# A change to a kernel

A Trainium2 kernel in raw Bass for eight cores. Each change is traced through the code before it is run; then its result is given, and at the end why.

## The inputs

From the reference program:

~~~python
kernel_name = 'mk_seq_preln_d1_jaxref_1024_cff915'
def setup_inputs(seed: int = 0):
    np.random.seed(seed)
    _w = jnp.asarray
    def _L0_attn_setup():
        import jax, jax.numpy as jnp
        import numpy as np
        B_SZ, T, D_MODEL, N_STATE = (4, 4096, 1024, 256)
        D_FF = (int(8 / 3 * D_MODEL) + 7) // 8 * 8
        EPS = 1e-06
        def _rmsnorm(x, w):
            rms = jnp.sqrt(jnp.mean(x * x, axis=-1, keepdims=True) + EPS)
            return x / rms * w
        key = jax.random.key(seed)
        ks = jax.random.split(key, 8)
        return {'x': jax.random.normal(ks[0], (B_SZ, T, D_MODEL), dtype=jnp.float32), 'log_lambda': jax.random.normal(ks[1], (N_STATE,), dtype=jnp.float32) * 0.5 + 3.0, 'B_w': jax.random.normal(ks[2], (N_STATE, D_MODEL), dtype=jnp.float32) / np.sqrt(D_MODEL), 'C_w': jax.random.normal(ks[3], (D_MODEL, N_STATE), dtype=jnp.float32) / np.sqrt(N_STATE), 'D_skip': jnp.zeros((D_MODEL,), dtype=jnp.float32), 'ssm_norm_w': jnp.ones((D_MODEL,), dtype=jnp.float32), 'ffn_norm_w': jnp.ones((D_MODEL,), dtype=jnp.float32), 'w1': jax.random.normal(ks[4], (D_FF, D_MODEL), dtype=jnp.float32) / np.sqrt(D_MODEL), 'w2': jax.random.normal(ks[5], (D_MODEL, D_FF), dtype=jnp.float32) / np.sqrt(D_FF), 'w3': jax.random.normal(ks[6], (D_FF, D_MODEL), dtype=jnp.float32) / np.sqrt(D_MODEL)}
    _L0_attn_in = _L0_attn_setup()
    def _L0_ffn_setup():
        import jax, jax.numpy as jnp
        import numpy as np
        EPS = 1e-05
        def rmsnorm(x):
            return x * jax.lax.rsqrt(jnp.mean(x * x, axis=-1, keepdims=True) + EPS)
        def act_quant(x):
            scale = 127.0 / jnp.clip(jnp.max(jnp.abs(x), axis=-1, keepdims=True), 1e-05)
            q = jnp.clip(jnp.round(x * scale), -128.0, 127.0) / scale
            return x + jax.lax.stop_gradient(q - x)
        def weight_quant(w):
            scale = 1.0 / jnp.clip(jnp.mean(jnp.abs(w)), 1e-05)
            q = jnp.clip(jnp.round(w * scale), -1.0, 1.0) / scale
            return w + jax.lax.stop_gradient(q - w)
        def bitlinear(x, w, b):
            xq = act_quant(rmsnorm(x))
            wq = weight_quant(w)
            return jnp.einsum('bsd,fd->bsf', xq, wq) + b
        key = jax.random.key(seed)
        k0, k1, k2 = jax.random.split(key, 3)
        B, S, D, F = (2, 8192, 1024, 4096)
        x = jax.random.normal(k0, (B, S, D), dtype=jnp.float32)
        w1 = jax.random.normal(k1, (F, D), dtype=jnp.float32) * (1.0 / np.sqrt(D))
        b1 = jnp.zeros((F,), dtype=jnp.float32)
        w2 = jax.random.normal(k2, (D, F), dtype=jnp.float32) * (1.0 / np.sqrt(F))
        b2 = jnp.zeros((D,), dtype=jnp.float32)
        return {'x': x, 'w1': w1, 'b1': b1, 'w2': w2, 'b2': b2}
    _L0_ffn_in = _L0_ffn_setup()
    _d = {
        "L0_attn_x": _L0_attn_in["x"],
        "L0_attn_log_lambda": _L0_attn_in["log_lambda"],
        "L0_attn_B_w": _L0_attn_in["B_w"],
        "L0_attn_C_w": _L0_attn_in["C_w"],
        "L0_attn_D_skip": _L0_attn_in["D_skip"],
        "L0_attn_ssm_norm_w": _L0_attn_in["ssm_norm_w"],
        "L0_attn_ffn_norm_w": _L0_attn_in["ffn_norm_w"],
        "L0_attn_w1": _L0_attn_in["w1"],
        "L0_attn_w2": _L0_attn_in["w2"],
        "L0_attn_w3": _L0_attn_in["w3"],
        "L0_ffn_w1": _L0_ffn_in["w1"],
        "L0_ffn_b1": _L0_ffn_in["b1"],
        "L0_ffn_w2": _L0_ffn_in["w2"],
        "L0_ffn_b2": _L0_ffn_in["b2"],
    }
    _x0 = _d["L0_attn_x"]
    _d["L0_attn_x"] = jax.random.normal(jax.random.fold_in(jax.random.key(seed), 1), (8, 4096, 1024), dtype=_x0.dtype)
    del _x0
    return _d
~~~

## The kernel

This version passes the check below. Parts that the changes do not touch are left out, as marked.

~~~python
import contextlib
import numpy as np
import concourse.bass as bass
import concourse.mybir as mybir
from concourse.bass_utils import run_bass_kernel_spmd
F32 = mybir.dt.float32
BF16 = mybir.dt.bfloat16
FP16 = mybir.dt.float16
FP8 = mybir.dt.float8e4
AF = mybir.ActivationFunctionType
ALU = mybir.AluOpType
AX = mybir.AxisListType
D = 1024
NST = 256
F1 = 2736
F2 = 4096
NC = D // 128
NF = 22
FSL = [(i * 128, min(128, F1 - i * 128)) for i in range(NF)]
GROUPS = [(0, 6), (6, 12), (12, 18), (18, 22)]
EPS_LN = 1e-5
EPS_S = 1e-6
EPS_BL = 1e-5
MAGIC = 12582912.0
HALF = 1536.0
PIECES = [(0, c * 128, j * 512) for c in range(8) for j in range(8)]
PIECES += [(1, c * 128, j * 512) for c in range(32) for j in range(2)]
NPC = len(PIECES)
NTQ = 2
class Waits:
    def __init__(self, e):
        self.e = e
        self.passed = {}
    def wait_ge(self, sem, value):
        if value > self.passed.get(sem.name, 0):
            self.passed[sem.name] = value
            self.e.wait_ge(sem, value)
def build(T=4096):
    TT = 256
    NT = T // TT
    NB = T // 128
    nc = bass.Bass("TRN2", target_bir_lowering=False)
    def dram(name, shape, dt, kind):
        return nc.dram_tensor(name, shape, dt, kind=kind)
# ... lines 45 to 59 left out
    out = dram("out", [T, D], F32, "ExternalOutput").ap()
    xqh = dram("xqh", [T, D], BF16, "Internal").ap()
    xoh = dram("xoh", [T, D], F32, "Internal").ap()
    f1h = dram("f1h", [D, F2], FP8, "Internal").ap()
    f2h = dram("f2h", [F2, D], FP8, "Internal").ap()
    FT = (f1T, f2T)
    FH = (f1h, f2h)
    rearr = lambda ap: ap.rearrange("(c p) t -> p c t", p=128)
    brow = lambda t, n: bass.AP(t, 0, [[0, 128], [1, n]])
    rows = lambda ap, k: ap[k * 128:(k + 1) * 128, :]
    es = contextlib.ExitStack()
    sem = lambda name: es.enter_context(nc.semaphore(name))
    sbA = lambda st, name, shape, dt: st.enter_context(nc.sbuf_tensor(name, shape, dt))
    psA = lambda name, shape: es.enter_context(nc.psum_tensor(name, shape, F32))
    IA = sbA(es, "IA", [128, NB], F32)
    SW = sbA(es, "SW", [128, 2], F32)
    NEGH = sbA(es, "NEGH", [128, 2], F32)
    NEG1 = sbA(es, "NEG1", [128, 1], F32)
    s1 = contextlib.ExitStack()
    w1sb = sbA(s1, "w1sb", [128, NC, F1], BF16)
    w3sb = sbA(s1, "w3sb", [128, NC, F1], BF16)
    ZT = sbA(s1, "ZT", [128, NC, TT], BF16)
    UT = sbA(s1, "UT", [128, NC, TT], BF16)
    bwsb = sbA(s1, "bwsb", [128, NC, NST], BF16)
    cwsb = sbA(s1, "cwsb", [128, 2, D], BF16)
    U = sbA(s1, "U", [128, D], BF16)
    Z = [sbA(s1, "Z%d" % b, [128, D], BF16) for b in range(2)]
    BUS = sbA(s1, "BUS", [128, 2, TT], F32)
    HSB = sbA(s1, "HSB", [128, 2, TT], BF16)
    GS = [sbA(s1, "GS%d" % i, [128, TT], BF16) for i in range(3)]
    GV = sbA(s1, "GV", [128, NF, TT], BF16)
    w2sb = sbA(s1, "w2sb", [128, NF, D], BF16)
    X = sbA(s1, "X", [128, 4, D], F32)
    Tb = [sbA(s1, "T%d" % b, [128, D], F32) for b in range(2)]
    Q = sbA(s1, "Q", [128, D], BF16)
    DP = sbA(s1, "DP", [128, D], F32)
    FNW = sbA(s1, "FNW", [128, D], F32)
    TQ = [sbA(s1, "TQ%d" % i, [128, 512], F32) for i in range(NTQ)]
    TM = sbA(s1, "TM", [128, 512], FP8)
    TO = [sbA(s1, "TO%d" % i, [128, 512], FP8) for i in range(2)]
    SUMS = sbA(s1, "SUMS", [128, NPC], F32)
    SM = sbA(s1, "SM", [128, 112], F32)
    spare = iter(range(0, 112, 2))
    def small(n):
        at = [next(spare) for _ in range((n + 1) // 2)][0]
        return SM[:, at:at + n]
    SUM2 = small(2)
    TH = small(4).rearrange("p (a b) -> p a b", a=2)
    LLS = small(2)
    SNWC = small(NC)
    STATE = small(2)
    STA, STE = [[small(12) for b in range(2)] for _ in range(2)]
    MVA, AR, AA, MVE = [[small(2) for b in range(2)] for _ in range(4)]
    NMA, MS, R3, NME, RE, MXE, GE = [[small(1) for b in range(2)] for _ in range(7)]
    ONES = TQ[0]
    s1.close()
    s2 = contextlib.ExitStack()
    f1q = sbA(s2, "f1q", [128, NC, F2], FP8)
# ... lines 118 to 120 left out
    XQT = [sbA(s2, "XQT%d" % i, [128, NC, 128], BF16) for i in range(3)]
    PRE = [sbA(s2, "PRE%d" % i, [128, 512], F32) for i in range(3)]
    SQJ = sbA(s2, "SQJ", [128, 512], BF16)
    MX8 = sbA(s2, "MX8", [128, 8], F32)
    MS8 = sbA(s2, "MS8", [128, 8], F32)
    SC = [sbA(s2, "SC%d" % i, [128, 1], F32) for i in range(2)]
    MR = sbA(s2, "MR", [128, 2], F32)
    R2 = sbA(s2, "R2", [128, 1], F32)
    G2 = sbA(s2, "G2", [128, 1], F32)
    IV = [sbA(s2, "IV%d" % i, [128, 1], F32) for i in range(2)]
    HQ = sbA(s2, "HQ", [128, F2], BF16)
    H = [sbA(s2, "H%d" % i, [128, F2], FP16) for i in range(2)]
    HQT = [sbA(s2, "HQT%d" % i, [128, F2 // 128, 128], BF16) for i in range(2)]
    XO = [sbA(s2, "XO%d" % i, [128, D], F32) for i in range(3)]
# ... lines 135 to 142 left out
    d_wg = [sem("d_wg%d" % g) for g in range(4)]
    d_w2 = [sem("d_w2%d" % h) for h in range(2)]
    d_x = [sem("d_x%d" % s) for s in range(4)]
    d_ut = sem("d_ut")
    d_zt = sem("d_zt")
    d_xo = [sem("d_xo%d" % s) for s in range(4)]
    d_xq = sem("d_xq")
    d_tq = [sem("d_tq%d" % i) for i in range(NTQ)]
    d_ts = [sem("d_ts%d" % i) for i in range(2)]
    a_set = sem("a_set")
    v_set = sem("v_set")
    g_set = sem("g_set")
    v_as = sem("v_as")
    v_w1, v_w2, v_w3, v_xr, v_z = [sem("v_" + k) for k in ("w1", "w2", "w3", "xr", "z")]
    v_sc = sem("v_sc")
# ... lines 158 to 163 left out
    v_tm = sem("v_tm")
    v_tn = sem("v_tn")
    v_th = sem("v_th")
    a_u, a_hs, a_si, a_sq, a_v, a_abs = [sem("a_" + k) for k in
                                         ("u", "hs", "si", "sq", "v", "abs")]
    p_bu, p_y, p_val, p_o, p_th = [sem("p_" + k) for k in
                                           ("bu", "y", "val", "o", "th")]
    g_a, g_r3, g_e1, g_e2 = [sem("g_" + k) for k in ("a", "r3", "e1", "e2")]
# ... lines 172 to 181 left out
    a_h, a_hsq = sem("a_h"), sem("a_hsq")
    g_sc, g_c = sem("g_sc"), sem("g_c")
    NG = NF
    slot = lambda t, b: 2 * (t % 2) + b
    P1 = {t: range(32 * (t - 1), 32 * t) for t in range(1, 5)}
    P2 = {t: range(13 * (t - 5), min(13 * (t - 4), NPC)) for t in range(5, 15)}
    def piece(ap, i):
        _, r, c = PIECES[i]
        return ap[r:r + 128, c:c + 512]
    def sync_prog(e):
        q = Waits(e)
        def load_x(t, b):
            s = slot(t, b)
            if t >= 2:
                k = 2 * (t - 2) + b
                q.wait_ge(d_xo[s], 16 * (t // 2))
                q.wait_ge(v_es, 3 * (k + 1))
                q.wait_ge(a_v, k + 1)
            elif t == 1:
                q.wait_ge(a_set, NC)
            e.dma_start(out=X[:, s, :], in_=rows(x, 2 * t + b)).then_inc(d_x[s], 16)
        def store_xo(t, b):
            s = slot(t, b)
            q.wait_ge(v_ev, 2 * t + b + 1)
            e.dma_start(out=rows(xoh, 2 * t + b), in_=X[:, s, :]).then_inc(d_xo[s], 16)
        def store_xq(t, b):
            q.wait_ge(v_q, 2 * t + b + 1)
            e.dma_start(out=rows(xqh, 2 * t + b), in_=Q[:]).then_inc(d_xq, 16)
        def turn_u(t, b):
            q.wait_ge(a_u, 2 * t + b + 1)
            if t:
                q.wait_ge(p_bu, t)
            e.dma_start_transpose(out=UT[:, :, b * 128:(b + 1) * 128], in_=U[:]).then_inc(d_ut, 16)
        def turn_z(t, b):
            q.wait_ge(v_z, 2 * t + b + 1)
            if t:
                q.wait_ge(p_val, NG * t)
            e.dma_start_transpose(out=ZT[:, :, b * 128:(b + 1) * 128],
                                  in_=Z[b][:]).then_inc(d_zt, 16)
        for b in range(2):
            load_x(0, b)
        e.dma_start(out=X[:, 2:4, :], in_=rearr(bwT)).then_inc(d_bw, 16)
        for dst, src in ((SNWC[:], snwc), (LLS[:], ll), (DP[:], brow(dsk, D)),
                         (Tb[0][:], brow(snw, D)), (FNW[:], brow(fnw, D))):
            e.dma_start(out=dst, in_=src).then_inc(d_small, 16)
        for b in range(2):
# ... lines 228 to 230 left out
        for b in range(2):
            turn_z(0, b)
        for t in range(NT):
            for b in range(2):
                if t:
                    store_xo(t - 1, b)
                if t and t + 1 < NT:
                    load_x(t + 1, b)
            for b in range(2):
                if t:
                    store_xq(t - 1, b)
            if t == NT - 1:
                q.wait_ge(p_val, NG * NT)
                q.wait_ge(d_ts[0], 16 * (NPC // 2))
                q.wait_ge(d_ts[1], 16 * (NPC // 2))
                for g in range(8):
                    e.dma_start(out=f1q[:, :, g * 512:(g + 1) * 512],
                                in_=rearr(f1h)[:, :, g * 512:(g + 1) * 512]).then_inc(d_f1[g], 16)
            if t + 1 < NT:
                for b in range(2):
                    turn_u(t + 1, b)
                for b in range(2):
                    turn_z(t + 1, b)
        def turn_xq(i):
            q.wait_ge(d_xq, 16 * (i + 1))
            if i >= 3:
                q.wait_ge(p_m6, 8 * (i - 2))
            e.dma_start_transpose(out=XQT[i % 3][:], in_=rows(xqh, i)).then_inc(d_xqt[i % 3], 16)
        def load_xo(i):
            q.wait_ge(d_xo[i % 4], 16 * (i // 4 + 1))
            if i >= 3:
                q.wait_ge(d_out[i % 3], 16 * (i // 3))
            e.dma_start(out=XO[i % 3][:], in_=rows(xoh, i)).then_inc(d_x2[i % 3], 16)
        def turn_hq(i):
            q.wait_ge(v_hq, i + 1)
            if i >= 2:
                q.wait_ge(p_m7, 2 * (i - 1))
            e.dma_start_transpose(out=HQT[i % 2][:], in_=HQ[:]).then_inc(d_hqt, 16)
        def store_out(i):
            q.wait_ge(v_fin, 2 * (i + 1))
            e.dma_start(out=rows(out, i), in_=XO[i % 3][:]).then_inc(d_out[i % 3], 16)
        for i in range(2):
            turn_xq(i)
        e.dma_start(out=B1T[:], in_=brow(b1d, F2)).then_inc(d_b, 16)
        e.dma_start(out=B2T[:], in_=brow(b2d, D)).then_inc(d_b, 16)
        for b in range(2):
            store_xo(NT - 1, b)
        for g in range(4):
            e.dma_start(out=f2q[:, 8 * g:8 * (g + 1), :],
# ... lines 280 to 285 left out
        for b in range(2):
            store_xq(NT - 1, b)
        turn_hq(0)
        for i in range(NB):
# ... lines 290 to 298 left out
    def pool_prog(e):
        q = Waits(e)
        def group(g):
            f0, f1 = GROUPS[g]
            c0, c1 = f0 * 128, min(f1 * 128, F1)
            for w, wT in ((w1sb, w1T), (w3sb, w3T)):
                e.dma_start(out=w[:, :, c0:c1], in_=rearr(wT)[:, :, c0:c1]).then_inc(d_wg[g], 16)
        def stats_a(t, b):
# ... lines 307 to 319 left out
            q.wait_ge(g_a, 4 * k + 3)
            e.tensor_scalar(out=NMA[b][:], in0=MVA[b][:, 0:1], scalar1=AA[b][:, 0:1],
                            scalar2=-1.0, op0=ALU.mult, op1=ALU.mult).then_inc(g_a, 1)
        def stats_z(t, b):
            k = 2 * t + b
            q.wait_ge(a_sq, k + 1)
            if t:
                q.wait_ge(v_z, k - 1)
                q.wait_ge(g_r3, 2 * (k - 1))
            e.tensor_scalar(out=MS[b][:], in0=MS[b][:], scalar1=1.0, scalar2=EPS_S,
                            op0=ALU.mult, op1=ALU.add).then_inc(g_r3, 1)
            q.wait_ge(g_r3, 2 * k + 1)
            e.tensor_tensor(out=R3[b][:], in0=MS[b][:], in1=NEGH[:, 0:1],
                            op=ALU.pow).then_inc(g_r3, 1)
        def stats_e(t, b):
            k = 2 * t + b
            q.wait_ge(v_es, 3 * (k + 1))
            if t:
                q.wait_ge(a_v, k - 1)
                q.wait_ge(g_e2, 4 * (k - 1))
            e.tensor_scalar(out=NME[b][:], in0=MVE[b][:, 0:1], scalar1=-1.0, scalar2=0.0,
                            op0=ALU.mult, op1=ALU.add).then_inc(g_e1, 1)
            e.tensor_scalar(out=RE[b][:], in0=MVE[b][:, 1:2], scalar1=1.0 + EPS_BL,
                            scalar2=EPS_BL * EPS_LN, op0=ALU.mult, op1=ALU.add).then_inc(g_e1, 1)
            q.wait_ge(g_e1, 3 * k + 2)
            e.tensor_tensor(out=RE[b][:], in0=RE[b][:], in1=NEGH[:, 0:1],
                            op=ALU.pow).then_inc(g_e1, 1)
        def scale_e(t, b):
            k = 2 * t + b
            q.wait_ge(v_mx, k + 1)
            q.wait_ge(g_e1, 3 * (k + 1))
            if t:
                q.wait_ge(v_q1, k - 1)
            e.tensor_scalar(out=MXE[b][:], in0=MXE[b][:], scalar1=RE[b][:], scalar2=1e-5,
                            op0=ALU.mult, op1=ALU.max).then_inc(g_e2, 1)
            q.wait_ge(g_e2, 4 * k + 1)
            e.tensor_scalar(out=IA[:, k:k + 1], in0=MXE[b][:], scalar1=1.0 / 127.0, scalar2=0.0,
                            op0=ALU.mult, op1=ALU.add).then_inc(g_e2, 1)
            q.wait_ge(g_set, 3)
            e.tensor_tensor(out=GE[b][:], in0=MXE[b][:], in1=NEG1[:], op=ALU.pow).then_inc(g_e2, 1)
            q.wait_ge(g_e2, 4 * k + 3)
            e.tensor_scalar(out=GE[b][:], in0=GE[b][:], scalar1=RE[b][:], scalar2=127.0,
                            op0=ALU.mult, op1=ALU.mult).then_inc(g_e2, 1)
        def load_1(i):
            if i >= NTQ:
                q.wait_ge(a_abs, i - NTQ + 1)
            e.dma_start(out=TQ[i % NTQ][:], in_=piece(FT[PIECES[i][0]], i)).then_inc(
                d_tq[i % NTQ], 16)
        def load_2(i):
            if i >= NTQ:
                q.wait_ge(v_tn, i - NTQ + 1)
            else:
                q.wait_ge(p_th, 1)
            n = NPC + i
            e.dma_start(out=TQ[n % NTQ][:], in_=piece(FT[PIECES[i][0]], i)).then_inc(
                d_tq[n % NTQ], 16)
        def store_2(i):
            q.wait_ge(v_tn, i + 1)
            e.dma_start(out=piece(FH[PIECES[i][0]], i), in_=TO[i % 2][:]).then_inc(d_ts[i % 2], 16)
        e.memset(NEGH[:], -0.5).then_inc(g_set, 1)
        e.memset(SUMS[:], 0.0).then_inc(g_set, 1)
        e.memset(NEG1[:], -1.0).then_inc(g_set, 1)
# ... lines 382 to 392 left out
            stats_z(0, b)
        for h in range(2):
            e.dma_start(out=w2sb[:, 11 * h:11 * (h + 1), :],
                        in_=rearr(w2T)[:, 11 * h:11 * (h + 1), :]).then_inc(d_w2[h], 16)
        def pieces(t, n):
            for _ in range(n):
                if t in P1 and nxt[0] < P1[t].stop:
                    load_1(nxt[0])
                    nxt[0] += 1
                elif t in P2 and nxt[1] < P2[t].stop:
                    if nxt[1] >= NTQ:
                        store_2(nxt[1] - NTQ)
                    load_2(nxt[1])
                    nxt[1] += 1
        nxt = [0, 0]
        for t in range(NT):
            last = t + 1 == NT
            for fs in range(NF):
                if t in P1 or fs in (2, 6, 9):
                    pieces(t, 1)
                if t and fs == 0:
                    stats_e(t - 1, 1)
                if t and fs == 1:
                    scale_e(t - 1, 0)
                if t and fs == 5:
                    scale_e(t - 1, 1)
                if not last and fs == 4:
                    stats_a(t + 1, 0)
                if not last and fs == 8:
                    stats_a(t + 1, 1)
                if not last and fs == 19:
                    stats_z(t + 1, 0)
                if not last and fs == 21:
                    stats_z(t + 1, 1)
            pieces(t, 10)
            if t + 1 not in P2 and t in P2:
                for i in range(NPC - NTQ, NPC):
                    store_2(i)
            stats_e(t, 0)
        stats_e(NT - 1, 1)
        for b in range(2):
            scale_e(NT - 1, b)
        def scale_in(i):
            q.wait_ge(g_e2, 4 * (i + 1))
            q.wait_ge(v_th, 5)
            if i >= 2:
                q.wait_ge(v_pre, 8 * (i - 1))
            e.tensor_scalar(out=SC[i % 2][:], in0=IA[:, i:i + 1], scalar1=SW[:, 0:1], scalar2=1.0,
                            op0=ALU.mult, op1=ALU.mult).then_inc(g_sc, 1)
        def chain(i):
            n = 6 * i
            q.wait_ge(v_rd, 2 * (i + 1))
            e.tensor_scalar(out=R2[:], in0=MR[:, 1:2], scalar1=1.0 / F2, scalar2=EPS_BL,
                            op0=ALU.mult, op1=ALU.add).then_inc(g_c, 1)
            q.wait_ge(g_c, n + 1)
            e.tensor_tensor(out=R2[:], in0=R2[:], in1=NEGH[:, 0:1], op=ALU.pow).then_inc(g_c, 1)
            q.wait_ge(g_c, n + 2)
            e.tensor_scalar(out=MR[:, 0:1], in0=MR[:, 0:1], scalar1=R2[:], scalar2=1e-5,
                            op0=ALU.mult, op1=ALU.max).then_inc(g_c, 1)
            q.wait_ge(g_c, n + 3)
            if i:
                q.wait_ge(v_hf, i)
            e.tensor_tensor(out=G2[:], in0=MR[:, 0:1], in1=NEG1[:], op=ALU.pow).then_inc(g_c, 1)
            q.wait_ge(g_c, n + 4)
            e.tensor_scalar(out=G2[:], in0=G2[:], scalar1=R2[:], scalar2=127.0,
                            op0=ALU.mult, op1=ALU.mult).then_inc(g_c, 1)
            if i >= 2:
                q.wait_ge(v_fin, 2 * (i - 1))
            e.tensor_scalar(out=IV[i % 2][:], in0=MR[:, 0:1], scalar1=SW[:, 1:2],
                            scalar2=1.0 / 127.0, op0=ALU.mult, op1=ALU.mult).then_inc(g_c, 1)
        for i in range(2):
            scale_in(i)
        for i in range(NB):
            chain(i)
            if i + 2 < NB:
                scale_in(i + 2)
    def act_prog(e):
        q = Waits(e)
        q.wait_ge(d_small, 80)
        q.wait_ge(d_bw, 16)
        for c in range(NC):
            e.activation(out=bwsb[:, c, :], in_=X[:, 2:4, :].rearrange(
                "p a (c n) -> p (a c) n", c=4)[:, c, :], func=AF.Copy,
                scale=SNWC[:, c:c + 1]).then_inc(a_set, 1)
        e.activation(out=LLS[:], in_=LLS[:], func=AF.Sigmoid).then_inc(a_set, 1)
        def u(t, b):
            k = 2 * t + b
            q.wait_ge(g_a, 4 * (k + 1))
            if k:
                q.wait_ge(d_ut, 16 * k)
            e.activation(out=U[:], in_=X[:, slot(t, b), :], func=AF.Identity, bias=NMA[b][:],
                         scale=AA[b][:, 0:1]).then_inc(a_u, 1)
        def hs(t):
            q.wait_ge(v_sc, 3 * t + 2)
            if t:
                q.wait_ge(p_y, 2 * t)
            e.activation(out=HSB[:], in_=BUS[:], func=AF.Copy).then_inc(a_hs, 1)
        def square(t, b):
            k = 2 * t + b
            q.wait_ge(v_w3, k + 1)
            if t:
                q.wait_ge(d_zt, 32 * t)
                q.wait_ge(g_r3, 2 * (k - 1))
            e.activation(out=Z[b][:], in_=Tb[b][:], func=AF.Square, scale=1.0 / 32.0,
                         accum_out=MS[b][:]).then_inc(a_sq, 1)
        def silu(t, fs):
            n = NF * t + fs
            fsz = FSL[fs][1]
            q.wait_ge(p_val, n + 1)
            if n >= 3:
                q.wait_ge(v_gv, n - 2)
            e.activation(out=GS[n % 3][0:fsz, :], in_=psG[n % 3][0:fsz, 0:TT],
                         func=AF.Silu).then_inc(a_si, 1)
        def centre(t, b):
            k = 2 * t + b
            q.wait_ge(g_e1, 3 * k + 3)
            if t + 1 < NT:
                q.wait_ge(v_z, k + 3)
            e.activation(out=Tb[b][:], in_=X[:, slot(t, b), :], func=AF.Identity,
                         bias=NME[b][:], scale=1.0).then_inc(a_v, 1)
        def abs_pieces(t, n):
            for _ in range(n):
                if t in P1 and nxt[0] < P1[t].stop:
                    i = nxt[0]
                    q.wait_ge(d_tq[i % NTQ], 16 * (i // NTQ + 1))
                    q.wait_ge(g_set, 2)
                    if i:
                        q.wait_ge(a_abs, i)
                    e.activation(out=TQ[i % NTQ][:], in_=TQ[i % NTQ][:], func=AF.Abs,
                                 accum_out=SUMS[:, i:i + 1]).then_inc(a_abs, 1)
                    nxt[0] += 1
        for b in range(2):
            u(0, b)
        hs(0)
        for b in range(2):
            square(0, b)
        nxt = [0]
        for t in range(NT):
            last = t + 1 == NT
            for fs in range(NF):
                silu(t, fs)
                abs_pieces(t, 1)
                if t and fs == 2:
                    centre(t - 1, 1)
                if not last and fs == 8:
                    u(t + 1, 0)
                if not last and fs == 11:
                    u(t + 1, 1)
                if not last and fs == 16:
                    hs(t + 1)
                if not last and fs == 19:
                    square(t + 1, 0)
                if not last and fs == 21:
                    square(t + 1, 1)
            abs_pieces(t, 10)
            centre(t, 0)
        centre(NT - 1, 1)
        for i in range(NB):
            for g in range(8):
                n = 8 * i + g
                q.wait_ge(v_pre, n + 1)
                if i >= 2:
                    q.wait_ge(v_hq, i - 1)
                e.activation(out=H[i % 2][:, g * 512:(g + 1) * 512], in_=PRE[n % 3][:],
                             func=AF.Gelu).then_inc(a_h, 1)
                q.wait_ge(a_h, n + 1)
                if n:
                    q.wait_ge(a_hsq, n)
                if i:
                    q.wait_ge(v_rd, 2 * i)
                e.activation(out=SQJ[:], in_=H[i % 2][:, g * 512:(g + 1) * 512], func=AF.Square,
                             accum_out=MS8[:, g:g + 1]).then_inc(a_hsq, 1)
    def pe_prog(e):
        q = Waits(e)
        def bu(t):
            if t == 0:
                q.wait_ge(a_set, NC)
            else:
                q.wait_ge(v_sc, 3 * t - 1)
            if t == 6:
                q.wait_ge(v_th, 2)
            q.wait_ge(d_ut, 32 * (t + 1))
            for n in range(2):
                for c in range(NC):
                    mm = e.matmul(psBU[:, n * TT:(n + 1) * TT], bwsb[:, c, n * 128:(n + 1) * 128],
                                  UT[:, c, :], start=(c == 0), stop=(c == NC - 1))
            mm.then_inc(p_bu, 1)
        def y(t, b):
            if t == 0:
                q.wait_ge(d_cw, 16)
            q.wait_ge(a_hs, t + 1)
            if t >= 2:
                q.wait_ge(v_ev, 2 * (t - 2) + b + 1)
            for h in range(2):
                for n in range(2):
                    mm = e.matmul(psO[b][:, h * 512:(h + 1) * 512],
                                  HSB[:, n, b * 128:(b + 1) * 128],
                                  cwsb[:, n, h * 512:(h + 1) * 512], start=(n == 0), stop=(n == 1))
            mm.then_inc(p_y, 1)
        def gate_val(t, fs):
            n = NF * t + fs
            off, fsz = FSL[fs]
            if t == 0:
                for g in range(4):
                    if fs == GROUPS[g][0]:
                        q.wait_ge(d_wg[g], 32)
            q.wait_ge(d_zt, 32 * (t + 1))
            if n >= 3:
                q.wait_ge(v_gv, n - 2)
            for k, w in enumerate((w1sb, w3sb)):
                for c in range(NC):
                    mm = e.matmul(psG[n % 3][0:fsz, k * TT:(k + 1) * TT], w[:, c, off:off + fsz],
                                  ZT[:, c, :], start=(c == 0), stop=(c == NC - 1))
            mm.then_inc(p_val, 1)
# ... lines 607 to 625 left out
        for t in range(NT):
# ... lines 627 to 637 left out
            if t == 4:
                q.wait_ge(v_th, 2)
                e.matmul(psBU[:, 0:2], ONES[:, 0:128], SUM2[:], start=True,
                         stop=True).then_inc(p_th, 1)
        def up(i):
            q.wait_ge(d_xqt[i % 3], 16 * (i // 3 + 1))
            for g in range(8):
                n = 8 * i + g
                if i == 0:
                    q.wait_ge(d_f1[g], 16)
                    q.wait_ge(v_gv, NF * NT)
                if n >= 4:
                    q.wait_ge(v_pre, n - 3)
# ... lines 651 to 655 left out
        def dn(i):
            if i < 2:
                q.wait_ge(v_ev, 2 * (NT - 1) + i + 1)
            else:
                q.wait_ge(v_fin, 2 * (i - 1))
# ... lines 661 to 674 left out
    def dve_prog(e):
        q = Waits(e)
        def stats(t, b):
            k = 2 * t + b
            s = slot(t, b)
            q.wait_ge(d_x[s], 16 * (t // 2 + 1))
            if t:
                q.wait_ge(g_a, 4 * (k - 1))
                q.wait_ge(v_w2, k - 1)
                q.wait_ge(v_as, 3 * (k - 1))
            for h in range(2):
                e.bn_stats(out=STA[b][:, 6 * h:6 * h + 6], in_=X[:, s, h * 512:(h + 1) * 512]).then_inc(v_as, 1)
            q.wait_ge(v_as, 3 * k + 2)
            e.bn_aggr(out=MVA[b][:], in_=STA[b]).then_inc(v_as, 1)
        def skip_1(t, b):
            k = 2 * t + b
            q.wait_ge(g_a, 4 * (k + 1))
            q.wait_ge(v_set, 2)
            if t >= 2:
                q.wait_ge(v_q, k - 3)
            if t:
                q.wait_ge(v_z, k - 1)
            e.tensor_scalar(out=Tb[b][:], in0=DP[:], scalar1=AA[b][:, 0:1], scalar2=AA[b][:, 1:2],
                            op0=ALU.mult, op1=ALU.add).then_inc(v_w1, 1)
        def skip_2(t, b):
            k = 2 * t + b
            q.wait_ge(v_w1, k + 1)
            e.scalar_tensor_tensor(out=Tb[b][:], in0=X[:, slot(t, b), :], scalar=MVA[b][:, 0:1],
                                   in1=Tb[b][:], op0=ALU.subtract, op1=ALU.mult).then_inc(v_w2, 1)
        def scan(t):
            for n in range(2):
# ... lines 706 to 718 left out
        def add_y(t, b):
            k = 2 * t + b
            q.wait_ge(p_y, k + 1)
            q.wait_ge(v_w2, k + 1)
            e.tensor_tensor(out=Tb[b][:], in0=Tb[b][:], in1=psO[b][:], op=ALU.add).then_inc(v_w3, 1)
        def skip_x(t, b):
            k = 2 * t + b
            xs = X[:, slot(t, b), :]
            q.wait_ge(v_w3, k + 1)
            e.tensor_tensor(out=xs, in0=xs, in1=Tb[b][:], op=ALU.add).then_inc(v_xr, 1)
        def norm_z(t, b):
            k = 2 * t + b
            q.wait_ge(g_r3, 2 * (k + 1))
            q.wait_ge(d_small, 80)
            e.scalar_tensor_tensor(out=Z[b][:], in0=Tb[b][:], scalar=R3[b][:], in1=FNW[:],
                                   op0=ALU.mult, op1=ALU.mult).then_inc(v_z, 1)
        def gate_val(t, fs):
            n = NF * t + fs
            fsz = FSL[fs][1]
            q.wait_ge(a_si, n + 1)
            q.wait_ge(p_val, n + 1)
            if t:
                q.wait_ge(p_o, 2 * t)
            e.tensor_tensor(out=GV[0:fsz, fs, :], in0=GS[n % 3][0:fsz, :],
                            in1=psG[n % 3][0:fsz, TT:2 * TT], op=ALU.mult).then_inc(v_gv, 1)
        def add_out(t, b):
            k = 2 * t + b
            xs = X[:, slot(t, b), :]
            q.wait_ge(p_o, k + 1)
            q.wait_ge(v_xr, k + 1)
            e.tensor_tensor(out=xs, in0=xs, in1=psO[b][:], op=ALU.add).then_inc(v_ev, 1)
            q.wait_ge(v_ev, k + 1)
            if t:
                q.wait_ge(g_e1, 3 * (k - 1))
                q.wait_ge(v_es, 3 * (k - 1))
            for h in range(2):
                e.bn_stats(out=STE[b][:, 6 * h:6 * h + 6],
                           in_=X[:, slot(t, b), h * 512:(h + 1) * 512]).then_inc(v_es, 1)
            q.wait_ge(v_es, 3 * k + 2)
            e.bn_aggr(out=MVE[b][:], in_=STE[b]).then_inc(v_es, 1)
        def peak(t, b):
            k = 2 * t + b
            q.wait_ge(a_v, k + 1)
            if t:
                q.wait_ge(g_e2, 4 * (k - 1))
            e.tensor_reduce(out=MXE[b][:], in_=Tb[b][:], axis=AX.X, op=ALU.max,
                            apply_absolute_value=True).then_inc(v_mx, 1)
        def quant(t, b):
            k = 2 * t + b
            q.wait_ge(g_e2, 4 * (k + 1))
            e.tensor_scalar(out=Tb[b][:], in0=Tb[b][:], scalar1=GE[b][:], scalar2=MAGIC,
                            op0=ALU.mult, op1=ALU.add).then_inc(v_q1, 1)
            q.wait_ge(v_q1, k + 1)
            if k:
                q.wait_ge(d_xq, 16 * k)
            e.tensor_scalar(out=Q[:], in0=Tb[b][:], scalar1=-MAGIC, scalar2=None,
                            op0=ALU.add).then_inc(v_q, 1)
        def tern(t, n):
            for _ in range(n):
                if t in P2 and nxt[0] < P2[t].stop:
                    i = nxt[0]
                    wi = PIECES[i][0]
                    m = NPC + i
                    w = TQ[m % NTQ]
                    q.wait_ge(v_th, 5)
                    q.wait_ge(d_tq[m % NTQ], 16 * (m // NTQ + 1))
                    if i:
                        q.wait_ge(v_tn, i)
                    e.tensor_scalar(out=TM[:], in0=w[:], scalar1=TH[:, 0, wi:wi + 1], scalar2=None,
                                    op0=ALU.is_gt, saturate=False).then_inc(v_tm, 1)
                    q.wait_ge(v_tm, i + 1)
                    if i >= 2:
                        q.wait_ge(d_ts[i % 2], 16 * (i // 2))
                    e.scalar_tensor_tensor(out=TO[i % 2][:], in0=w[:], scalar=TH[:, 1, wi:wi + 1],
                                           in1=TM[:], op0=ALU.is_lt, op1=ALU.subtract,
                                           reverse1=True, saturate=False).then_inc(v_tn, 1)
                    nxt[0] += 1
        e.memset(STATE[:], 0.0).then_inc(v_set, 1)
        for b in range(2):
            stats(0, b)
        q.wait_ge(d_small, 80)
        e.tensor_tensor(out=DP[:], in0=DP[:], in1=Tb[0][:], op=ALU.mult).then_inc(v_set, 1)
        for b in range(2):
            skip_1(0, b)
# ... lines 803 to 807 left out
        for b in range(2):
            norm_z(0, b)
        nxt = [0]
        for t in range(NT):
            last = t + 1 == NT
            for fs in range(NF):
                gate_val(t, fs)
                if t and fs == 1:
                    peak(t - 1, 0)
                if t and fs == 3:
                    quant(t - 1, 0)
                if t and fs == 5:
                    peak(t - 1, 1)
                if t and fs == 7:
                    quant(t - 1, 1)
                if fs in (2, 6, 9):
                    tern(t, 1)
                if last:
                    continue
                if fs == 4:
                    stats(t + 1, 0)
                if fs == 8:
# ... lines 830 to 838 left out
                if fs == 20:
                    skip_x(t + 1, 0)
            if not last:
                norm_z(t + 1, 0)
                skip_x(t + 1, 1)
                norm_z(t + 1, 1)
            if t == 4:
                q.wait_ge(a_abs, NPC)
                e.tensor_reduce(out=SUM2[:], in_=SUMS[:].rearrange("p (a b) -> p a b", a=2),
                                axis=AX.X, op=ALU.add).then_inc(v_th, 1)
                e.memset(ONES[:, 0:128], 1.0).then_inc(v_th, 1)
            tern(t, 5)
            add_out(t, 0)
            tern(t, 5)
            add_out(t, 1)
            if t == 4:
                q.wait_ge(p_th, 1)
                e.tensor_scalar(out=SW[:], in0=psBU[:, 0:2], scalar1=1.0 / (D * F2), scalar2=1e-5,
                                op0=ALU.mult, op1=ALU.max).then_inc(v_th, 1)
                q.wait_ge(v_th, 3)
                e.tensor_scalar(out=TH[:, 0, :], in0=SW[:], scalar1=0.5, scalar2=None,
                                op0=ALU.mult).then_inc(v_th, 1)
                e.tensor_scalar(out=TH[:, 1, :], in0=SW[:], scalar1=-0.5, scalar2=None,
                                op0=ALU.mult).then_inc(v_th, 1)
        for b in range(2):
            peak(NT - 1, b)
        for b in range(2):
            quant(NT - 1, b)
        def pre(i, g):
            n = 8 * i + g
            q.wait_ge(p_m6, n + 1)
            q.wait_ge(g_sc, i + 1)
            q.wait_ge(d_b, 32)
            if n >= 3:
                q.wait_ge(a_h, n - 2)
            e.scalar_tensor_tensor(out=PRE[n % 3][:], in0=PS6[n % 4][:], scalar=SC[i % 2][:],
                                   in1=B1T[:, g * 512:(g + 1) * 512], op0=ALU.mult,
                                   op1=ALU.add).then_inc(v_pre, 1)
        def hmax(i, g):
            n = 8 * i + g
            q.wait_ge(a_h, n + 1)
            if i:
                q.wait_ge(v_rd, 2 * i)
            e.tensor_reduce(out=MX8[:, g:g + 1], in_=H[i % 2][:, g * 512:(g + 1) * 512], axis=AX.X,
                            op=ALU.max, apply_absolute_value=True).then_inc(v_hm, 1)
        def first(i):
            for g in range(8):
                pre(i, g)
                if g:
                    hmax(i, g - 1)
            hmax(i, 7)
            q.wait_ge(v_hm, 8 * (i + 1))
            q.wait_ge(a_hsq, 8 * (i + 1))
            if i:
                q.wait_ge(g_c, 6 * i)
            e.tensor_reduce(out=MR[:, 0:1], in_=MX8[:], axis=AX.X, op=ALU.max).then_inc(v_rd, 1)
            e.tensor_reduce(out=MR[:, 1:2], in_=MS8[:], axis=AX.X, op=ALU.add).then_inc(v_rd, 1)
        def quant_h(i):
            q.wait_ge(g_c, 6 * i + 5)
            e.tensor_scalar(out=H[i % 2][:], in0=H[i % 2][:], scalar1=G2[:], scalar2=HALF,
                            op0=ALU.mult, op1=ALU.add).then_inc(v_hf, 1)
            q.wait_ge(v_hf, i + 1)
            if i:
                q.wait_ge(d_hqt, 16 * i)
            e.tensor_scalar(out=HQ[:], in0=H[i % 2][:], scalar1=-HALF, scalar2=None,
                            op0=ALU.add).then_inc(v_hq, 1)
        def skip_b(i):
            q.wait_ge(d_x2[i % 3], 16 * (i // 3 + 1))
            e.tensor_tensor(out=XO[i % 3][:], in0=XO[i % 3][:], in1=B2T[:],
                            op=ALU.add).then_inc(v_xb, 1)
        def final(i):
            q.wait_ge(v_xb, i + 1)
            q.wait_ge(g_c, 6 * (i + 1))
            for h in range(2):
                hs = slice(h * 512, (h + 1) * 512)
                q.wait_ge(p_m7, 2 * i + h + 1)
                e.scalar_tensor_tensor(out=XO[i % 3][:, hs], in0=psO[i % 2][:, hs],
                                       scalar=IV[i % 2][:], in1=XO[i % 3][:, hs], op0=ALU.mult,
                                       op1=ALU.add).then_inc(v_fin, 1)
# ... lines 918 to 957 left out
def kernel(**inputs):
    x = np.asarray(inputs["L0_attn_x"], dtype=np.float32)
    B = x.shape[0]
# ... lines 961 to 971 left out
~~~

## The check

Each version is built for the chip and then run in the instruction-level simulator with its race detector on. The run must end, and the outputs must be finite and agree with the reference within bounds. A version can fail by a data race, a semaphore race, a deadlock, NaN or inf, wrong values, a read of memory that it has not written, or a refusal by the build. The simulator fills memory that was never written with NaN and refuses most reads of bytes that still belong to an earlier tile.

## Change 1, to the kernel above

~~~diff
--- before.py
+++ after.py
@@ -26,7 +26,7 @@
 PIECES = [(0, c * 128, j * 512) for c in range(8) for j in range(8)]
 PIECES += [(1, c * 128, j * 512) for c in range(32) for j in range(2)]
 NPC = len(PIECES)
-NTQ = 2
+NTQ = 4
 class Waits:
     def __init__(self, e):
         self.e = e
@@ -82,8 +82,7 @@
     UT = sbA(s1, "UT", [128, NC, TT], BF16)
     bwsb = sbA(s1, "bwsb", [128, NC, NST], BF16)
     cwsb = sbA(s1, "cwsb", [128, 2, D], BF16)
-    U = sbA(s1, "U", [128, D], BF16)
-    Z = [sbA(s1, "Z%d" % b, [128, D], BF16) for b in range(2)]
+    R = [sbA(s1, "R%d" % b, [128, D], BF16) for b in range(2)]
     BUS = sbA(s1, "BUS", [128, 2, TT], F32)
     HSB = sbA(s1, "HSB", [128, 2, TT], BF16)
     GS = [sbA(s1, "GS%d" % i, [128, TT], BF16) for i in range(3)]
@@ -91,7 +90,6 @@
     w2sb = sbA(s1, "w2sb", [128, NF, D], BF16)
     X = sbA(s1, "X", [128, 4, D], F32)
     Tb = [sbA(s1, "T%d" % b, [128, D], F32) for b in range(2)]
-    Q = sbA(s1, "Q", [128, D], BF16)
     DP = sbA(s1, "DP", [128, D], F32)
     FNW = sbA(s1, "FNW", [128, D], F32)
     TQ = [sbA(s1, "TQ%d" % i, [128, 512], F32) for i in range(NTQ)]
@@ -146,8 +144,9 @@
     d_ut = sem("d_ut")
     d_zt = sem("d_zt")
     d_xo = [sem("d_xo%d" % s) for s in range(4)]
-    d_xq = sem("d_xq")
+    d_xq = [sem("d_xq%d" % b) for b in range(2)]
     d_tq = [sem("d_tq%d" % i) for i in range(NTQ)]
+    d_tw = [sem("d_tw%d" % i) for i in range(NTQ)]
     d_ts = [sem("d_ts%d" % i) for i in range(2)]
     a_set = sem("a_set")
     v_set = sem("v_set")
@@ -185,6 +184,8 @@
     slot = lambda t, b: 2 * (t % 2) + b
     P1 = {t: range(32 * (t - 1), 32 * t) for t in range(1, 5)}
     P2 = {t: range(13 * (t - 5), min(13 * (t - 4), NPC)) for t in range(5, 15)}
+    P2_FIRST = min(P2)
+    TERN = (2, 6, 9, 14, 16, 17)
     def piece(ap, i):
         _, r, c = PIECES[i]
         return ap[r:r + 128, c:c + 512]
@@ -206,18 +207,18 @@
             e.dma_start(out=rows(xoh, 2 * t + b), in_=X[:, s, :]).then_inc(d_xo[s], 16)
         def store_xq(t, b):
             q.wait_ge(v_q, 2 * t + b + 1)
-            e.dma_start(out=rows(xqh, 2 * t + b), in_=Q[:]).then_inc(d_xq, 16)
+            e.dma_start(out=rows(xqh, 2 * t + b), in_=R[b][:]).then_inc(d_xq[b], 16)
         def turn_u(t, b):
             q.wait_ge(a_u, 2 * t + b + 1)
             if t:
                 q.wait_ge(p_bu, t)
-            e.dma_start_transpose(out=UT[:, :, b * 128:(b + 1) * 128], in_=U[:]).then_inc(d_ut, 16)
+            e.dma_start_transpose(out=UT[:, :, b * 128:(b + 1) * 128], in_=R[b][:]).then_inc(d_ut, 16)
         def turn_z(t, b):
             q.wait_ge(v_z, 2 * t + b + 1)
             if t:
                 q.wait_ge(p_val, NG * t)
             e.dma_start_transpose(out=ZT[:, :, b * 128:(b + 1) * 128],
-                                  in_=Z[b][:]).then_inc(d_zt, 16)
+                                  in_=R[b][:]).then_inc(d_zt, 16)
         for b in range(2):
             load_x(0, b)
         e.dma_start(out=X[:, 2:4, :], in_=rearr(bwT)).then_inc(d_bw, 16)
@@ -252,7 +253,7 @@
                 for b in range(2):
                     turn_z(t + 1, b)
         def turn_xq(i):
-            q.wait_ge(d_xq, 16 * (i + 1))
+            q.wait_ge(d_xq[i % 2], 16 * (i // 2 + 1))
             if i >= 3:
                 q.wait_ge(p_m6, 8 * (i - 2))
             e.dma_start_transpose(out=XQT[i % 3][:], in_=rows(xqh, i)).then_inc(d_xqt[i % 3], 16)
@@ -360,19 +361,11 @@
             q.wait_ge(g_e2, 4 * k + 3)
             e.tensor_scalar(out=GE[b][:], in0=GE[b][:], scalar1=RE[b][:], scalar2=127.0,
                             op0=ALU.mult, op1=ALU.mult).then_inc(g_e2, 1)
-        def load_1(i):
-            if i >= NTQ:
-                q.wait_ge(a_abs, i - NTQ + 1)
+        def load_2(i):
+            if i < NTQ:
+                q.wait_ge(p_th, 1)
             e.dma_start(out=TQ[i % NTQ][:], in_=piece(FT[PIECES[i][0]], i)).then_inc(
-                d_tq[i % NTQ], 16)
-        def load_2(i):
-            if i >= NTQ:
-                q.wait_ge(v_tn, i - NTQ + 1)
-            else:
-                q.wait_ge(p_th, 1)
-            n = NPC + i
-            e.dma_start(out=TQ[n % NTQ][:], in_=piece(FT[PIECES[i][0]], i)).then_inc(
-                d_tq[n % NTQ], 16)
+                d_tw[i % NTQ], 16)
         def store_2(i):
             q.wait_ge(v_tn, i + 1)
             e.dma_start(out=piece(FH[PIECES[i][0]], i), in_=TO[i % 2][:]).then_inc(d_ts[i % 2], 16)
@@ -396,20 +389,16 @@
                         in_=rearr(w2T)[:, 11 * h:11 * (h + 1), :]).then_inc(d_w2[h], 16)
         def pieces(t, n):
             for _ in range(n):
-                if t in P1 and nxt[0] < P1[t].stop:
-                    load_1(nxt[0])
+                if t in P2 and nxt[0] < P2[t].stop:
+                    i = nxt[0]
+                    store_2(i)
+                    if i + NTQ < NPC:
+                        load_2(i + NTQ)
                     nxt[0] += 1
-                elif t in P2 and nxt[1] < P2[t].stop:
-                    if nxt[1] >= NTQ:
-                        store_2(nxt[1] - NTQ)
-                    load_2(nxt[1])
-                    nxt[1] += 1
-        nxt = [0, 0]
+        nxt = [0]
         for t in range(NT):
             last = t + 1 == NT
             for fs in range(NF):
-                if t in P1 or fs in (2, 6, 9):
-                    pieces(t, 1)
                 if t and fs == 0:
                     stats_e(t - 1, 1)
                 if t and fs == 1:
@@ -424,14 +413,17 @@
                     stats_z(t + 1, 0)
                 if not last and fs == 21:
                     stats_z(t + 1, 1)
-            pieces(t, 10)
-            if t + 1 not in P2 and t in P2:
-                for i in range(NPC - NTQ, NPC):
-                    store_2(i)
+                if fs in TERN:
+                    pieces(t, 1)
+            pieces(t, 3)
             stats_e(t, 0)
+            pieces(t, 4)
+            if t + 1 == P2_FIRST:
+                for i in range(NTQ):
+                    load_2(i)
+        scale_e(NT - 1, 0)
         stats_e(NT - 1, 1)
-        for b in range(2):
-            scale_e(NT - 1, b)
+        scale_e(NT - 1, 1)
         def scale_in(i):
             q.wait_ge(g_e2, 4 * (i + 1))
             q.wait_ge(v_th, 5)
@@ -478,9 +470,11 @@
         def u(t, b):
             k = 2 * t + b
             q.wait_ge(g_a, 4 * (k + 1))
-            if k:
-                q.wait_ge(d_ut, 16 * k)
-            e.activation(out=U[:], in_=X[:, slot(t, b), :], func=AF.Identity, bias=NMA[b][:],
+            if t == 1:
+                q.wait_ge(d_zt, 32)
+            elif t > 1:
+                q.wait_ge(d_xq[b], 16 * (t - 1))
+            e.activation(out=R[b][:], in_=X[:, slot(t, b), :], func=AF.Identity, bias=NMA[b][:],
                          scale=AA[b][:, 0:1]).then_inc(a_u, 1)
         def hs(t):
             q.wait_ge(v_sc, 3 * t + 2)
@@ -490,10 +484,10 @@
         def square(t, b):
             k = 2 * t + b
             q.wait_ge(v_w3, k + 1)
-            if t:
-                q.wait_ge(d_zt, 32 * t)
+            q.wait_ge(d_ut, 32 * (t + 1))
+            if t:
                 q.wait_ge(g_r3, 2 * (k - 1))
-            e.activation(out=Z[b][:], in_=Tb[b][:], func=AF.Square, scale=1.0 / 32.0,
+            e.activation(out=R[b][:], in_=Tb[b][:], func=AF.Square, scale=1.0 / 32.0,
                          accum_out=MS[b][:]).then_inc(a_sq, 1)
         def silu(t, fs):
             n = NF * t + fs
@@ -510,16 +504,20 @@
                 q.wait_ge(v_z, k + 3)
             e.activation(out=Tb[b][:], in_=X[:, slot(t, b), :], func=AF.Identity,
                          bias=NME[b][:], scale=1.0).then_inc(a_v, 1)
+        def load_abs(i):
+            e.dma_start(out=TQ[i % NTQ][:], in_=piece(FT[PIECES[i][0]], i)).then_inc(
+                d_tq[i % NTQ], 16)
         def abs_pieces(t, n):
             for _ in range(n):
                 if t in P1 and nxt[0] < P1[t].stop:
                     i = nxt[0]
                     q.wait_ge(d_tq[i % NTQ], 16 * (i // NTQ + 1))
                     q.wait_ge(g_set, 2)
-                    if i:
-                        q.wait_ge(a_abs, i)
                     e.activation(out=TQ[i % NTQ][:], in_=TQ[i % NTQ][:], func=AF.Abs,
                                  accum_out=SUMS[:, i:i + 1]).then_inc(a_abs, 1)
+                    if i and i - 1 + NTQ < NPC:
+                        q.wait_ge(a_abs, i)
+                        load_abs(i - 1 + NTQ)
                     nxt[0] += 1
         for b in range(2):
             u(0, b)
@@ -531,7 +529,8 @@
             last = t + 1 == NT
             for fs in range(NF):
                 silu(t, fs)
-                abs_pieces(t, 1)
+                if fs not in (2, 8, 11, 16, 19, 21):
+                    abs_pieces(t, 1)
                 if t and fs == 2:
                     centre(t - 1, 1)
                 if not last and fs == 8:
@@ -544,7 +543,10 @@
                     square(t + 1, 0)
                 if not last and fs == 21:
                     square(t + 1, 1)
-            abs_pieces(t, 10)
+            if t == 0:
+                for i in range(NTQ):
+                    load_abs(i)
+            abs_pieces(t, 16)
             centre(t, 0)
         centre(NT - 1, 1)
         for i in range(NB):
@@ -730,7 +732,7 @@
             k = 2 * t + b
             q.wait_ge(g_r3, 2 * (k + 1))
             q.wait_ge(d_small, 80)
-            e.scalar_tensor_tensor(out=Z[b][:], in0=Tb[b][:], scalar=R3[b][:], in1=FNW[:],
+            e.scalar_tensor_tensor(out=R[b][:], in0=Tb[b][:], scalar=R3[b][:], in1=FNW[:],
                                    op0=ALU.mult, op1=ALU.mult).then_inc(v_z, 1)
         def gate_val(t, fs):
             n = NF * t + fs
@@ -769,19 +771,20 @@
             e.tensor_scalar(out=Tb[b][:], in0=Tb[b][:], scalar1=GE[b][:], scalar2=MAGIC,
                             op0=ALU.mult, op1=ALU.add).then_inc(v_q1, 1)
             q.wait_ge(v_q1, k + 1)
-            if k:
-                q.wait_ge(d_xq, 16 * k)
-            e.tensor_scalar(out=Q[:], in0=Tb[b][:], scalar1=-MAGIC, scalar2=None,
+            if t + 1 < NT:
+                q.wait_ge(d_zt, 32 * (t + 2))
+            else:
+                q.wait_ge(d_xq[b], 16 * t)
+            e.tensor_scalar(out=R[b][:], in0=Tb[b][:], scalar1=-MAGIC, scalar2=None,
                             op0=ALU.add).then_inc(v_q, 1)
         def tern(t, n):
             for _ in range(n):
                 if t in P2 and nxt[0] < P2[t].stop:
                     i = nxt[0]
                     wi = PIECES[i][0]
-                    m = NPC + i
-                    w = TQ[m % NTQ]
+                    w = TQ[i % NTQ]
                     q.wait_ge(v_th, 5)
-                    q.wait_ge(d_tq[m % NTQ], 16 * (m // NTQ + 1))
+                    q.wait_ge(d_tw[i % NTQ], 16 * (i // NTQ + 1))
                     if i:
                         q.wait_ge(v_tn, i)
                     e.tensor_scalar(out=TM[:], in0=w[:], scalar1=TH[:, 0, wi:wi + 1], scalar2=None,
@@ -820,7 +823,7 @@
                     peak(t - 1, 1)
                 if t and fs == 7:
                     quant(t - 1, 1)
-                if fs in (2, 6, 9):
+                if fs in TERN:
                     tern(t, 1)
                 if last:
                     continue
@@ -847,9 +850,12 @@
                 e.tensor_reduce(out=SUM2[:], in_=SUMS[:].rearrange("p (a b) -> p a b", a=2),
                                 axis=AX.X, op=ALU.add).then_inc(v_th, 1)
                 e.memset(ONES[:, 0:128], 1.0).then_inc(v_th, 1)
-            tern(t, 5)
+            tern(t, 3)
             add_out(t, 0)
-            tern(t, 5)
+            if last:
+                peak(t, 0)
+                quant(t, 0)
+            tern(t, 4)
             add_out(t, 1)
             if t == 4:
                 q.wait_ge(p_th, 1)
@@ -860,10 +866,6 @@
                                 op0=ALU.mult).then_inc(v_th, 1)
                 e.tensor_scalar(out=TH[:, 1, :], in0=SW[:], scalar1=-0.5, scalar2=None,
                                 op0=ALU.mult).then_inc(v_th, 1)
-        for b in range(2):
-            peak(NT - 1, b)
-        for b in range(2):
-            quant(NT - 1, b)
         def pre(i, g):
             n = 8 * i + g
             q.wait_ge(p_m6, n + 1)
@@ -884,6 +886,10 @@
         def first(i):
             for g in range(8):
                 pre(i, g)
+                if i == 0 and g == 2:
+                    peak(NT - 1, 1)
+                if i == 0 and g == 4:
+                    quant(NT - 1, 1)
                 if g:
                     hmax(i, g - 1)
             hmax(i, 7)
~~~

### Trace

1. The hunks in order.
- `NTQ` 2→4: `TQ`, `d_tq`, new `d_tw`.
- `U`, `Z[0..1]`, `Q` become `R[0..1]`; each `R` is [128,1024] BF16, 2048 bytes per partition.
- `d_xq` becomes a list of two; `P2_FIRST` = 5 and `TERN` are added.
- sync: `store_xq`, `turn_u`, `turn_z` use `R[b]`; `turn_xq` waits `d_xq[i % 2]`.
- pool: `load_1` goes, `load_2` signals `d_tw`, `pieces` stores then reloads, and the order of `scale_e`/`stats_e` at the end changes.
- act: `u` and `square` write `R[b]` under new waits; `load_abs` DMAs come from this queue.
- DVE: `norm_z` and `quant` write `R[b]`; `tern` counts change; `peak`/`quant` of the last tile move, the b=1 pair into `first(0)`.

2. Abs pieces. At t=0 act issues `load_abs(0..3)`. Piece 0 waits `d_tq[0]`≥16. Piece 1 runs its Abs, then `q.wait_ge(a_abs, i)` with i=1 and loads piece 4 into `TQ[0]`, whose Abs has finished. Last: i=124 loads piece 127; later pieces load nothing. Trips per tile are 16 inside the loop (22−6) plus 16 after, so 32, equal to `P1`. `d_tq[3]` ends at 16·32, which piece 127 awaits. One load per slot is in flight, so each wait can be met only by its own load.

3. Tern pieces. DVE does 6+3+4=13 per tile, and so does pool; `P2[14]` holds 117..127. Could pool wait on a tern that itself waits on pool? At fs 2 pool waits `v_tn` after issuing `scale_e(t-1,0)` at fs 1, and DVE reaches its tern at fs 2 before `quant` at fs 3. At fs 6 DVE has passed `peak(t-1,1)`; the matching `scale_e` went out at pool fs 5. At the tail, DVE runs tern 3, `add_out(t,0)`, tern 4; pool runs pieces 3, `stats_e(t,0)`, pieces 4. No cycle.
`load_2(0..3)` at the end of t=4 follows `p_th`≥1, which follows the matmul that reads `ONES = TQ[0]`. `load_2(i+4)` follows `v_tn`≥i+1, the last read of that slot. `store_2(127)` brings `d_ts` to 16·64, the count the f1 load awaits.

4. `R[b]` in the steady state, t=1 as middle example. `u(2,b)` waits `d_xq[b]`≥16, the store of `quant(0,b)`. `turn_u(2,b)` follows `a_u`. `square(2,b)` waits `d_ut`≥96, both transposes of every earlier pair and this one. `norm_z` follows through `g_r3`. `turn_z` follows `v_z`. `quant(1,b)` waits `d_zt`≥32·3, all transposes up to tile 2. For `u(1,b)` the wait is `d_zt`≥32. Each reuse inside this chain is ordered.
Progress: `u(t+1,0)` at act fs 8 needs `store_xq(t-1,0)`, queued behind `load_x(t+1,1)`, which needs `a_v` from `centre(t-1,1)` at act fs 2. That precedes fs 8. From act, `quant(t-1,1)` at DVE fs 7 needs nothing after the silu of fs 7. No cycle.

5. Ending. DVE at t=15: `peak(15,0)` needs `centre(15,0)`, which needs `stats_e(15,0)`; pool issues that, then `scale_e(15,0)`, before `stats_e(15,1)`. `quant(15,0)` waits `d_xq[0]`≥240, the store of tile 14. `peak(15,1)` sits after `pre(0,2)`; the first three `pre` need no `a_h`, so act can finish `centre(15,1)` first. The last tile's code therefore runs. It now writes `R[1]` in the middle of `first(0)`, though, after phase 2 has begun to write the s2 tiles.

6. Space. `U`+`Z`+`Q` took 2048+4096+2048=8192 bytes; `R` takes 4096, so 4096 are saved. `TQ` grows by 2·2048=4096. In bytes, the s1 tiles sum to 43776·2 + 4096·4 + 4096 (R) + 2048 + 1024 + 1536 + 11264 + 45056 + 16384 + 8192 + 4096·2 + 8192 + 512 + 1024 + 512 + 448 = 212416, plus 148 ahead of them: 212564, against about 208 KiB. It fits, and the total equals the old one.

7. Where does `R` lie relative to s2? `s1.close()` gives the bytes back and s2 reuses them from the same start. Offsets from that start: w1sb, w3sb end at 87552; ZT 91648; UT 95744; bwsb 99840; cwsb 103936. So `R[0]` = 103936..105984 and `R[1]` = 105984..108032. The old `Q` lay after `Tb`, at 195584..197632.
s2: f1q 32768, then three left-out lines, which must hold f2q, B1T and B2T. f2q is FP8 [128,32,1024], 32768. B1T and B2T take 16384+4096 if F32, or half of that if two-byte. So XQT starts at S = 86016 (F32) or S = 75776 (two-byte). XQT 6144, PRE 6144, SQJ 1024 and about 288 bytes of small tiles give HQ at S+13600, H[0] at S+21792, H[1] at S+29984; s2 ends at S+66848, at most 152864.
For S=86016: HQ = 99616..107808 and H[0] = 107808..116000. HQ covers all of `R[0]` and most of `R[1]`; H[0] covers the last 224 bytes of `R[1]`. For S=75776: H[0] = 97568..105760 and H[1] = 105760..113952 cover `R`. Old `Q` at 195584 lay beyond the end of s2 in both cases. The exact tile depends on the left-out lines; the overlap with HQ or H holds for both widths.

8. Is anything holding the phase 2 writers back until `store_xq(15,b)` has read `R[b]`? The store waits `v_q`≥31 or 32 and signals `d_xq[b]`. The writer of HQ is `quant_h(0)`, which waits `g_c`, `v_hf`, and `d_hqt` only for i>0. The first writer of H is act's Gelu, which waits `v_pre`, and `v_hq` for i≥2. Neither waits `d_xq`. The only waits on it that reach count 256 are `turn_xq` on sync for tiles 30 and 31, far later. An unseen line cannot use `d_xq` as a single semaphore any more, since it is now a list. `v_q` shows only that the quantised tile was written, not that the DMA read it. The Trainium skill's DMA page states that only the full completion count shows that a DMA has finished. So the DMA read of `R[b]` and the HQ/H write are unordered.

9. A second effect for S=86016: Gelu g=0 writes H[0] bytes 107808..108832. `quant(15,1)` after `pre(0,4)` then writes `R[1]` up to 108032, over columns 0..111 of H[0]. `pre(0,4)` waits `a_h`≥2, so the overwrite comes after Gelu 0, and `quant_h(0)` reads wrong numbers.

10. Weighing. The steady-state chains, counts and space all close. The fault lies in the last tile: `R` sits in bytes that phase 2 tiles take over, whereas `Q` did not. The unordered accesses arise for either bias width; the race detector should report the unordered pair. The forecast is a data race between the last tile's `R` traffic and the HQ/H accesses.

Verdict before the run: it fails with a data race (chance of passing: 10 in 100).

### Result

The version deadlocked.

~~~text
DeadlockException: Deadlock detected!
simulate(): machine quiescent with 5 timeline(s) still parked — deadlock:
  Core 0: PL waits for DVE, DVE waits for PL.
  Core 0: PL is stuck at I-21627 (EventSemaphore, just before kernel.py:354): v_mx (Sem144) is 31 and must be >= 32. DVE I-15427 (TensorReduce, kernel.py:766) would add 1, but comes 10 instructions after I-15417, where DVE is stuck.
  Core 0: DVE is stuck at I-15417 (EventSemaphore, just before kernel.py:876): g_sc (Sem199) is 0 and must be >= 1. PL I-21637 (TensorScalarPtr, kernel.py:432) would add 1, but comes 10 instructions after I-21627, where PL is stuck; 31 more instructions would add to it.
  Core 0: PE is stuck at I-7993 (EventSemaphore, just before kernel.py:654): v_pre (Sem190) is 0 and must be >= 1. DVE I-15419 (TensorScalarPtr, kernel.py:876) would add 1, but comes 2 instructions after I-15417, where DVE is stuck; 255 more instructions would add to it.
  Core 0: SP is stuck at I-22548 (EventSemaphore, just before kernel.py:210): v_q (Sem146) is 31 and must be >= 32. DVE I-15440 (TensorScalarPtr, kernel.py:778) would add 1, but comes 23 instructions after I-15417, where DVE is stuck.
  Core 0: ACT is stuck at I-18973 (EventSemaphore, just before kernel.py:558): v_pre (Sem190) is 0 and must be >= 1. DVE I-15419 (TensorScalarPtr, kernel.py:876) would add 1, but comes 2 instructions after I-15417, where DVE is stuck; 255 more instructions would add to it.
~~~

## Trying a fix

At kernel.py:354 the pool engine, in `scale_e(NT - 1, 1)`, waits for `v_mx` 32. Its increment is DVE's `peak(NT - 1, 1)`, which the change moved behind `pre(0, 2)`. DVE is stopped at `pre(0, 0)`, waiting for `g_sc` 1, which `scale_in(0)` gives only after that `scale_e`. PE, ACT and SP wait behind this pair. A repair must issue `scale_in(0)` first, which keeps the moved peak. Placed after `stats_e(NT - 1, 1)`, both `scale_in` calls follow `v_es` 48, so PE has finished with the bytes that `SC` takes over. Step 8 names a second fault that this stop likely hid: `R` shares bytes with `HQ` or `H` while the last tile still uses it. Allocating `R` after `Tb`, where `Q` was, cures that without another wait.

~~~diff
--- before.py
+++ after.py
@@ -83,5 +83,4 @@
     bwsb = sbA(s1, "bwsb", [128, NC, NST], BF16)
     cwsb = sbA(s1, "cwsb", [128, 2, D], BF16)
-    R = [sbA(s1, "R%d" % b, [128, D], BF16) for b in range(2)]
     BUS = sbA(s1, "BUS", [128, 2, TT], F32)
     HSB = sbA(s1, "HSB", [128, 2, TT], BF16)
@@ -91,4 +90,5 @@
     X = sbA(s1, "X", [128, 4, D], F32)
     Tb = [sbA(s1, "T%d" % b, [128, D], F32) for b in range(2)]
+    R = [sbA(s1, "R%d" % b, [128, D], BF16) for b in range(2)]
     DP = sbA(s1, "DP", [128, D], F32)
     FNW = sbA(s1, "FNW", [128, D], F32)
@@ -424,5 +424,4 @@
         scale_e(NT - 1, 0)
         stats_e(NT - 1, 1)
-        scale_e(NT - 1, 1)
         def scale_in(i):
             q.wait_ge(g_e2, 4 * (i + 1))
@@ -455,4 +454,5 @@
         for i in range(2):
             scale_in(i)
+        scale_e(NT - 1, 1)
         for i in range(NB):
             chain(i)
~~~

`scale_in(0)` and `scale_in(1)` need only `g_e2` 8 and `v_th` 5, both long reached, so DVE passes `pre(0, 2)`, reaches `peak(NT - 1, 1)` and frees `scale_e`. The space total is unchanged; `R` now starts 189440 bytes into s1, beyond the s2 end of at most 152864. `BUS` to `Tb` move down by 4096, and `X` still starts above s2. Left-out lines leave some risk of another race, but a pass is likely. Chance of passing: 85 in 100.

The patched version passed the check.

The run confirms that the two repairs together pass; it was not made on a chip. Moving `scale_e(NT - 1, 1)` behind the first two `scale_in` calls cures the cycle and keeps the moved peak. Moving `R` was not tested alone, and the s2 offsets that it is judged by rest on left-out lines, so the race is unproven. "A repair must issue `scale_in(0)` first" is false: moving `peak` and `quant` before `first(0)` would also do. "`v_es` 48" is false: `q.wait_ge(v_es, 3 * (k + 1))` with k=31 waits for 96.

## Why change 1 failed

The deciding rule comes from the code and message: an instruction behind an unmet wait in its queue cannot signal. The Trainium skill's hang page lists unsatisfiable waits as a cause of hangs, so a chip would hang too. In the first kernel both `peak(NT - 1, b)` calls preceded `first`, so it was safe for Pool to issue `scale_e(NT - 1, 1)` before `scale_in(0)`.

The trace in hindsight. Step 5 is wrong. It checked `peak(15,0)`, then said of `peak(15,1)`: "the first three `pre` need no `a_h`, so act can finish `centre(15,1)` first. The last tile's code therefore runs." It never asked who supplies the `g_sc` wait of `pre(0,0)`, though the printed Pool order answers that. The quoted reason is also loose: `hmax(0, 0)`, before `pre(0, 2)`, waits `a_h`≥1; that closes, since `centre(15,1)` needs only `stats_e`, already issued.

Steps 7 to 9 describe a second, likely fault, which no run showed; its exact bytes rest on inferred left-out shapes. On the trace's own offsets, the patched version lacks that overlap. Step 10 ranked the race first, though the cycle precedes every `HQ` or `H` write.

To carry over. When a change moves work behind other instructions on one engine, list the waits of every instruction now ahead of it. Check that no supplier of those waits must itself first wait, directly or through other engines, on the moved work.
